# Retention and softmax attention layers with top-2 expert routing and channel mixing

A Trainium2 kernel in raw Bass, and a series of changes to it. Each change is traced through the code, then its result is given.

The kernel keeps the tokens of 8 batches in `X` as 16 tiles of 128 lanes and runs normalised attention, mixture-of-experts and channel-mixing stages over them. Each engine has its own program, and semaphores order the engines, with two halves of most buffers used in turn by parity. In a mixture-of-experts stage VectorE computes top-2 routing, SP stores the normalised tokens from `xn` into `kept`, and Pool gathers them into 39 slot tiles sorted by expert. TensorE, ScalarE and VectorE run the gated expert on each slot tile, Pool scatters the result into `back`, and SP fetches the two rows of each token into `yback` for VectorE to add to `X`. These DMAs signal their ends through `kept_done`, `gathered`, `scattered` and `fetched`.

## The inputs

The reference program's inputs, by name, type and shape:

~~~text
L0_attn_x: float32 [8, 256, 128]
L0_attn_Wq: float32 [128, 128]
L0_attn_bq: float32 [128]
L0_attn_Wk: float32 [128, 128]
L0_attn_bk: float32 [128]
L0_attn_Wv: float32 [128, 128]
L0_attn_bv: float32 [128]
L0_attn_Wo: float32 [128, 128]
L0_attn_bo: float32 [128]
L0_attn_gamma: float32 [128]
L0_attn_beta: float32 [128]
L0_ffn_gate_w: float32 [8, 128]
L0_ffn_w1: float32 [8, 128, 448]
L0_ffn_w3: float32 [8, 128, 448]
L0_ffn_w2: float32 [8, 448, 128]
L1_attn_Wq: float32 [128, 128]
L1_attn_bq: float32 [128]
L1_attn_Wk: float32 [128, 128]
L1_attn_bk: float32 [128]
L1_attn_Wv: float32 [128, 128]
L1_attn_bv: float32 [128]
L1_attn_Wo: float32 [128, 128]
L1_attn_bo: float32 [128]
L1_ffn_W_r: float32 [128, 128]
L1_ffn_W_k: float32 [128, 128]
L1_ffn_W_v: float32 [128, 128]
L1_ffn_mu_r: float32 [128]
L1_ffn_mu_k: float32 [128]
~~~

## The kernel

This version passes the check below. Parts that the changes do not touch are left out, as marked.

~~~python
from contextlib import ExitStack
import numpy as np
import concourse.bass as bass
from concourse import mybir
F32 = mybir.dt.float32
BF16 = mybir.dt.bfloat16
I32 = mybir.dt.int32
U32 = mybir.dt.uint32
ALU = mybir.AluOpType
ACT = mybir.ActivationFunctionType
AX_X = mybir.AxisListType.X
P = 128
B, S, D = 8, 256, 128
TILES = B * S // P
TPB = S // P
H = 16
HD = D // H
QH = P // 2
HG = 4
HR = H // HG
MW = HD * HR
E = 8
TOPK = 2
PAD = TILES // 2
PAIRS = TOPK * TILES
SLOT_TILES = (PAIRS * P + E * (P - 1)) // P
I = 448
NCH = 4
IC = I // NCH
DECAY = 0.95
EPS = 1e-5
SCALE = float(HD) ** -0.5
C_IDENT, C_MASK, C_BLOCK, C_QDECAY, C_HEAD, C_KDECAY, C_RANK = 0, 128, 256, 384, 512, 528, 529
C_BEFORE = C_RANK + E
C_LANE = C_BEFORE + P
C_TILE_ROWS = C_LANE + P
C_LOWER = C_TILE_ROWS + TILES
C_PAIR = C_LOWER + E * E
C_SPARE = C_PAIR + PAIRS
C_COLS = C_SPARE + SLOT_TILES
V_NAMES = ["L0_attn_bq", "L0_attn_bk", "L0_attn_bo", "L0_attn_gamma", "L0_attn_beta",
           "L1_attn_bq", "L1_attn_bk", "L1_ffn_mu_r", "L1_ffn_mu_k"]
R_NAMES = ["L0_attn_bv", "L0_attn_bk", "L1_attn_bv", "L1_attn_bo"]
W_NAMES = ["L0_attn_Wq", "L0_attn_Wk", "L0_attn_Wv", "L0_attn_Wo"]
WT_NAMES = ["L1_attn_Wq", "L1_attn_Wk", "L1_attn_Wv", "L1_attn_Wo", "L1_ffn_W_r", "L1_ffn_W_k", "L1_ffn_W_v"]
# ... lines 46 to 63 left out
LANE_PIECE = 8
KEEP = 4
ROUNDER = 1.5 * 2.0 ** 23
ds = bass.ds
def build(nc, io, out):
    with ExitStack() as ctx:
        def sb(name, shape, dt=F32):
            return ctx.enter_context(nc.sbuf_tensor(name, shape, dt))
        def sems(stage, names):
            return {n: ctx.enter_context(nc.semaphore(f"{stage}_{n}")) for n in names.split()}
        X = sb("X", [P, TILES, D])
# ... lines 75 to 77 left out
        rows = sb("rows", [P, len(R_NAMES), D])
        ones = sb("ones", [1, P])
        W = sb("W", [P, len(W_NAMES) + len(WT_NAMES), D])
        gateT = sb("gateT", [P, E])
# ... lines 82 to 110 left out
        LG = sb("LG", [P, TILES, E])
        rt = sb("rt", [P, 6, TILES, E])
        rs = sb("rs", [P, 8, TILES])
        all_ones = sb("all_ones", [P, P])
        run = sb("run", [P, 2, PAD + TILES, E])
        seat = sb("seat", [P, TILES, E])
        fill = sb("fill", [P, E, TILES])
        tri = sb("tri", [P, E, E])
        need = sb("need", [P, E])
        begin = sb("begin", [P, E])
        place = sb("place", [P, 4, PAIRS])
        own = sb("own", [1, 2, SLOT_TILES, E])
        expert_f = sb("expert_f", [1, SLOT_TILES])
        expert = sb("expert", [1, SLOT_TILES], I32)
        slot = sb("slot", [P, 6, SLOT_TILES])
        source = sb("source", [P, SLOT_TILES], U32)
        target = sb("target", [P, SLOT_TILES], U32)
        source_now = sb("source_now", [P, 2, 1], U32)
        target_now = sb("target_now", [P, 2, 1], U32)
        pool_turn = sb("pool_turn", [1, 2])
        xg = sb("xg", [P, 2, D])
        xs = sb("xs", [P, 2, P])
        sg = sb("sg", [P, 2, I])
        hb = sb("hb", [P, 2, I])
        hT = sb("hT", [IC, 2, NCH, P])
        ys = sb("ys", [P, 2, D])
        lane_of = att.rearrange("p n r g q -> p (n r g) q")[:, 0:PAIRS, :]
        claim = att.rearrange("p n r g q -> p (n r g q)")[:, PAIRS * P:PAIRS * (P + 2 * SLOT_TILES)].rearrange(
            "p (n k a) -> p n k a", k=2, a=SLOT_TILES)
        yback = Qm.rearrange("p n r g s -> p (n r g s)")[:, 0:PAIRS * D].rearrange("p (k t d) -> p k t d", k=TOPK, d=D)
        spare = Qm.rearrange("p n r g s -> p (n r g s)")[:, PAIRS * D:]
        mixed = spare[:, 0:8 * S].rearrange("p (n k s) -> p n k s", n=2, s=S)
        rgate = spare[:, 8 * S:10 * S].rearrange("p (n s) -> p n s", n=2)
        kact = spare[:, 10 * S:14 * S].rearrange("p (n k s) -> p n k s", n=2, s=S)
        rv = spare[:, 14 * S:16 * S].rearrange("p (n s) -> p n s", n=2)
        ps = ctx.enter_context(nc.psum_tensor("ps", [P, 8, 512], F32))
# ... lines 147 to 159 left out
        def vec(name):
            n = V_NAMES.index(name)
            return vecs[:, n:n + 1]
        def row(name):
            return rows[:, R_NAMES.index(name), :]
        def w(name):
            return W[:, (W_NAMES + WT_NAMES).index(name), :]
        ld = sems("load", "const x small w moe")
        su = sems("setup", "zeros consts stats")
        final = sems("final", "stored")
        nm = sems("norm", "mean var root newton ready")
        norm_names = "xn xnT xT x_done stats "
        MO = {n: sems(n, norm_names + "lg lgT sum") for n in ("moe1", "moe2")}
        me = sems("moe", "rt exp both count claim lanes slots expert source target "
                  "source_now target_now xg_ps xs gu sg h hT_ps hT y ys")
        kept_done, gathered, scattered = ([ctx.enter_context(nc.semaphore(f"{n}{par}")) for par in range(2)]
                                          for n in ("kept_done", "gathered", "scattered"))
        turned = [ctx.enter_context(nc.semaphore(f"turned{k}")) for k in range(2)]
        fetched = [ctx.enter_context(nc.semaphore(f"fetched{n}")) for n in range(TILES // KEEP)]
        RW = {n: sems(n, norm_names + "shift mix rk rgate krelu kact v rv") for n in ("rwkv1", "rwkv2")}
        attn_names = norm_names + "qk_ps v_ps q k qm vm sc at av oT yps "
        AT = {"attn0": sems("attn0", attn_names + "vfull kd qd st_ps st ymv ym yvar gm_ps gm dev gv_ps gv groot grs ab yn ynT"),
              "attn1": sems("attn1", attn_names + "sc16 hmax mx sub ex den rden at_pool")}
        def batches(eng, front, heavy, tail):
            def turn(i):
                front(i * 2 + 2, 0)
                heavy(i * 2 + 1, 1)
                tail(i * 2, 0)
                front(i * 2 + 3, 1)
                heavy(i * 2 + 2, 0)
                tail(i * 2 + 1, 1)
            front(0, 0)
            front(1, 1)
            heavy(0, 0)
            turn(0)
            with eng.Fori(1, B // 2 - 1) as i:
                turn(i)
            heavy(B - 1, 1)
            tail(B - 2, 0)
            tail(B - 1, 1)
        def nothing(b, par):
            pass
        def after(eng, sem, value):
            if not isinstance(value, int) or value > 0:
                eng.wait_ge(sem, value)
        def two_before(eng, sem, b, each=1):
            after(eng, sem, (b - 1) * each)
        def norm_vector(dve, turn, before):
            dve.wait_ge(*before)
# ... lines 209 to 211 left out
            dve.wait_ge(nm["mean"], turn * 6 + 3)
            nc.vector.tensor_scalar(mean[:, :], nrm[:, 3, :], 0.5, None, ALU.mult).then_inc(nm["mean"], 1)
            nc.vector.scalar_tensor_tensor(nrm[:, 4, :], nrm[:, 4, :], 0.25, nrm[:, 4, :], ALU.mult,
                                           ALU.mult).then_inc(nm["mean"], 1)
            nc.vector.tensor_scalar(nrm[:, 5, :], nrm[:, 5, :], 1.0 / D, EPS, ALU.mult, ALU.add).then_inc(nm["mean"], 1)
            dve.wait_ge(nm["mean"], turn * 6 + 6)
            nc.vector.tensor_tensor(nrm[:, 0, :], nrm[:, 4, :], nrm[:, 5, :], ALU.add).then_inc(nm["var"], 1)
            dve.wait_ge(nm["root"], turn + 1)
            nc.vector.reciprocal(nrm[:, 2, :], nrm[:, 1, :]).then_inc(nm["newton"], 1)
            dve.wait_ge(nm["newton"], turn * 4 + 1)
            nc.vector.tensor_tensor(nrm[:, 3, :], nrm[:, 2, :], nrm[:, 2, :], ALU.mult).then_inc(nm["newton"], 1)
            dve.wait_ge(nm["newton"], turn * 4 + 2)
            nc.vector.tensor_tensor(nrm[:, 3, :], nrm[:, 3, :], nrm[:, 0, :], ALU.mult).then_inc(nm["newton"], 1)
            dve.wait_ge(nm["newton"], turn * 4 + 3)
            nc.vector.tensor_scalar(nrm[:, 3, :], nrm[:, 3, :], -0.5, 1.5, ALU.mult, ALU.add).then_inc(nm["newton"], 1)
            dve.wait_ge(nm["newton"], turn * 4 + 4)
            nc.vector.tensor_tensor(nrm[:, 2, :], nrm[:, 2, :], nrm[:, 3, :], ALU.mult).then_inc(nm["ready"], 1)
            dve.wait_ge(nm["ready"], turn + 1)
        def norm_scalar(act, turn):
            act.wait_ge(nm["var"], turn + 1)
            nc.scalar.activation(nrm[:, 1, :], nrm[:, 0, :], ACT.Sqrt).then_inc(nm["root"], 1)
        def front_vector(dve, s, b, par, m=None):
            two_before(dve, s["xnT"], b)
            if m is not None:
                after(dve, kept_done[par], m * 16 * B // 2 + (b - par) * 8)
            for j in range(TPB):
                t = b * TPB + j
                nc.vector.tensor_scalar(xn[:, par, j, :], X[:, t, :], mean[:, ds(t, 1)], nrm[:, 2, ds(t, 1)],
                                        ALU.subtract, ALU.mult).then_inc(s["xn"], 1)
        def front_tensor(pe, s, b, par, bank=0):
            pe.wait_ge(s["xn"], b * TPB + TPB)
            after(pe, s["xT"], b)
            nc.tensor.transpose(ps[:, bank, 0:P], xn[:, par, 0, :], ident)
            nc.tensor.transpose(ps[:, bank, P:S], xn[:, par, 1, :], ident).then_inc(s["xnT"], 1)
        def front_scalar(act, s, b, par, bank=0):
            act.wait_ge(s["xnT"], b + 1)
            nc.scalar.copy(xT[:, par, 1:S + 1], ps[:, bank, 0:S]).then_inc(s["xT"], 1)
        def tile_stats(dve, s, t, updates):
            if updates is not None:
                dve.wait_ge(s["x_done"], updates)
            nc.vector.bn_stats(bn[:, t, :], X[:, t, :]).then_inc(s["stats"], 1)
        def update_batch(dve, s, b, src, stats=True):
            tiles = X[:, ds(b * TPB, TPB), :]
            nc.vector.tensor_tensor(tiles, tiles, src.rearrange("p (j d) -> p j d", j=TPB),
                                    ALU.add).then_inc(s["x_done"], 1)
            if stats:
                for j in range(TPB):
                    tile_stats(dve, s, b * TPB + j, b + 1)
        ROUTE_STEPS = 44
        ROUTE_DIFF = 12
        def moe_front_vector(dve, s, m, turn, before):
            norm_vector(dve, turn, before)
            def tail(b, par):
                dve.wait_ge(s["lg"], b + 1)
                nc.vector.tensor_copy(LG[:, ds(b * TPB, TPB), :],
                                      ps[:, 2 + par, 0:TPB * E].rearrange("p (j e) -> p j e", j=TPB)).then_inc(s["lgT"], 1)
            batches(dve, lambda b, par: front_vector(dve, s, b, par, m), nothing, tail)
            dve.wait_ge(s["lgT"], B)
            step = [0]
            def link(ins):
                step[0] += 1
                ins.then_inc(me["rt"], 1)
                dve.wait_ge(me["rt"], m * ROUTE_STEPS + step[0])
            def wide(n):
                return rs[:, n, :].unsqueeze(2).broadcast_to([P, TILES, E])
            ranks = rank.unsqueeze(1).broadcast_to([P, TILES, E])
            v = nc.vector
            for k, src in ((0, LG[:, :, :]), (1, rt[:, 2])):
                link(v.tensor_reduce(rs[:, k, :], src, AX_X, ALU.max))
                link(v.tensor_tensor(rt[:, 0], src, wide(k), ALU.is_equal))
                link(v.tensor_tensor(rt[:, 1], rt[:, 0], ranks, ALU.mult))
                link(v.tensor_reduce(rs[:, 2, :], rt[:, 1], AX_X, ALU.max))
                link(v.tensor_tensor(rt[:, 3 + k], rt[:, 1], wide(2), ALU.is_equal))
                if k == 0:
                    link(v.scalar_tensor_tensor(rt[:, 2], rt[:, 3], -3.0e38, LG[:, :, :], ALU.mult, ALU.add))
            link(v.tensor_tensor(rs[:, 3, :], rs[:, 1, :], rs[:, 0, :], ALU.subtract))
            assert step[0] == ROUTE_DIFF
            v.tensor_tensor(rt[:, 5], rt[:, 3], rt[:, 4], ALU.add).then_inc(me["both"], 1)
            dve.wait_ge(me["exp"], m + 1)
            link(v.tensor_scalar(rs[:, 5, :], rs[:, 4, :], 1.0, None, ALU.add))
            link(v.reciprocal(rs[:, 6, :], rs[:, 5, :]))
            link(v.tensor_tensor(rs[:, 7, :], rs[:, 6, :], rs[:, 4, :], ALU.mult))
            dve.wait_ge(me["count"], m + 1)
            link(v.tensor_copy(run[:, 0, PAD:, :], ps[:, 1, 0:TILES * E].rearrange("p (t e) -> p t e", e=E)))
# ... lines 296 to 308 left out
            link(v.scalar_tensor_tensor(seat[:, :, :], begin[:, :].unsqueeze(1).broadcast_to([P, TILES, E]), float(P),
                                        seat[:, :, :], ALU.mult, ALU.add))
            for k in range(TOPK):
                link(v.tensor_tensor(rt[:, k], rt[:, 3 + k], seat[:, :, :], ALU.mult))
            link(v.tensor_reduce(place[:, 0, :], rt[:, 0:TOPK].rearrange("p k t e -> p (k t) e"), AX_X, ALU.add))
            link(v.tensor_scalar(place[:, 1, :], place[:, 0, :], 1.0 / P, -0.5 + 0.5 / P, ALU.mult, ALU.add))
            link(v.tensor_scalar(place[:, 1, :], place[:, 1, :], ROUNDER, None, ALU.add))
            link(v.tensor_scalar(place[:, 2, :], place[:, 1, :], ROUNDER, None, ALU.subtract))
            link(v.scalar_tensor_tensor(place[:, 3, :], place[:, 2, :], -float(P), place[:, 0, :], ALU.mult, ALU.add))
            tiles_of = [P, PAIRS, SLOT_TILES]
            link(v.tensor_tensor(claim[:, :, 0, :], place[:, 2, :].unsqueeze(2).broadcast_to(tiles_of),
                                 lane[:, 0:SLOT_TILES].unsqueeze(1).broadcast_to(tiles_of), ALU.is_equal))
            link(v.tensor_tensor(claim[:, :, 1, :], rs[:, 6:8, :].rearrange("p k t -> p (k t)").unsqueeze(2).broadcast_to(tiles_of),
# ... lines 322 to 337 left out
            link(v.tensor_scalar(slot[:, 3, :], slot[:, 3, :], -1.0, 0.0, ALU.add, ALU.max))
            v.tensor_copy(source[:, :], slot[:, 3, :]).then_inc(me["source"], 1)
            link(v.tensor_scalar(slot[:, 4, :], slot[:, 0, :], 0.5, None, ALU.is_lt))
            link(v.tensor_tensor(slot[:, 4, :], slot[:, 4, :], spare_row, ALU.mult))
            link(v.scalar_tensor_tensor(slot[:, 5, :], slot[:, 0, :], -1.0, slot[:, 4, :], ALU.add, ALU.add))
            v.tensor_copy(target[:, :], slot[:, 5, :]).then_inc(me["target"], 1)
            assert step[0] == ROUTE_STEPS
        def moe_front_scalar(act, s, m, turn):
            norm_scalar(act, turn)
            def front(b, par):
                two_before(act, s["lg"], b)
                front_scalar(act, s, b, par)
            batches(act, front, nothing, nothing)
            act.wait_ge(me["rt"], m * ROUTE_STEPS + ROUTE_DIFF)
            nc.scalar.activation(rs[:, 4, :], rs[:, 3, :], ACT.Exp).then_inc(me["exp"], 1)
        def moe_front_tensor(pe, s, before):
            pe.wait_ge(*before)
            def heavy(b, par):
                pe.wait_ge(s["xT"], b + 1)
                two_before(pe, s["lgT"], b)
                nc.tensor.matmul(ps[:, 2 + par, 0:E], xT[:, par, 1:P + 1], gateT[:, :], start=True, stop=True)
                nc.tensor.matmul(ps[:, 2 + par, E:2 * E], xT[:, par, P + 1:S + 1], gateT[:, :],
                                 start=True, stop=True).then_inc(s["lg"], 1)
            batches(pe, lambda b, par: front_tensor(pe, s, b, par), heavy, nothing)
        def dispatch_tensor(pe, s, m):
            pe.wait_ge(me["both"], m + 1)
            pe.wait_ge(s["xT"], B)
            taken = rt[:, 5].rearrange("p t e -> p (t e)")
# ... lines 366 to 375 left out
        def keep_tokens(sp, s, kept):
            for b in range(B):
                sp.wait_ge(s["xn"], (b + 1) * TPB)
                sp.dma_start(kept[b * S:(b + 1) * S, :].rearrange("(t p) d -> p t d", p=P),
                             xn[:, b % 2]).then_inc(kept_done[b % 2], 16)
        def slot_tiles(eng, step, drain, peel=1, spare=0):
            end = (SLOT_TILES - spare) // 2
            for n in range(2 * peel):
                step(n, n % 2)
            with eng.Fori(peel, end) as i:
                step(i * 2, 0)
                step(i * 2 + 1, 1)
            for n in range(end * 2, SLOT_TILES):
                step(n, n % 2)
            drain()
        def there(n, back):
            return not isinstance(n, int) or n >= back
        def moved(n, par, m):
            return m * 16 * ((SLOT_TILES + 1 - par) // 2) + (n - par + 2) * 8
        def after_moved(eng, sem, n, par, m):
            if not isinstance(n, int) or n >= 0:
                eng.wait_ge(sem[par], moved(n, par, m))
        AHEAD = 3
        BEHIND = 5
        def moe_pool(pool, s, m, kept, back):
            for par in range(2):
                pool.wait_ge(kept_done[par], (m + 1) * 16 * B // 2)
            pool.wait_ge(me["source"], m + 1)
            pool.wait_ge(me["target"], m + 1)
            def wait_taken(k, n):
                after(pool, turned[k], m * SLOT_TILES + n)
                nc.gpsimd.tensor_tensor(pool_turn[:, k:k + 1], ones[:, 0:1], ones[:, 0:1], ALU.add).then_inc(turned[k], 1)
            def gather(n, par):
                after(pool, me["xg_ps"], m * SLOT_TILES + n - 1)
                pool.wait_ge(me["source_now"], m * SLOT_TILES + n + 1)
                wait_taken(0, n)
                nc.gpsimd.indirect_dma_start(xg[:, par, :], None, kept,
                                             bass.IndirectOffsetOnAxis(ap=source_now[:, par, :], axis=0)).then_inc(gathered[par], 16)
            def scatter(n, par):
                pool.wait_ge(me["target_now"], m * SLOT_TILES + n + 1)
                pool.wait_ge(me["ys"], m * SLOT_TILES + n + 1)
                wait_taken(1, n)
                nc.gpsimd.indirect_dma_start(back, bass.IndirectOffsetOnAxis(ap=target_now[:, par, :], axis=0),
                                             ys[:, par, :], None).then_inc(scattered[par], 16)
            def step(n, par):
                gather(n, par)
                if there(n, BEHIND):
                    scatter(n - BEHIND, 1 - par)
            def drain():
                for n in range(SLOT_TILES - BEHIND, SLOT_TILES):
                    scatter(n, n % 2)
            slot_tiles(pool, step, drain, peel=3)
        def moe_tensor(pe, m):
            pe.wait_ge(me["expert"], m + 1)
            pe.wait_ge(me["source"], m + 1)
            def expert_of(n):
                return pe.value_load(expert[0:1, ds(n, 1)], min_val=0, max_val=E - 1)
            def turn_tokens(n, par):
                pe.wait_ge(gathered[par], moved(n, par, m))
                after(pe, me["xs"], m * SLOT_TILES + n)
                nc.tensor.transpose(ps[:, 7, 0:P], xg[:, par, :], ident).then_inc(me["xg_ps"], 1)
            def gate_up(n, par):
                e = expert_of(n)
                pe.wait_ge(me["xs"], m * SLOT_TILES + n + 1)
                after(pe, me["h"], m * SLOT_TILES + n - 1)
                nc.tensor.matmul(ps[:, 2 * par, 0:I], xs[:, par, :], W1[:, e, :], start=True, stop=True)
                nc.tensor.matmul(ps[:, 2 * par + 1, 0:I], xs[:, par, :], W3[:, e, :], start=True,
                                 stop=True).then_inc(me["gu"], 1)
            def turn_hidden(n, par):
                pe.wait_ge(me["h"], m * SLOT_TILES + n + 1)
                after(pe, me["hT"], m * SLOT_TILES + n - 1)
                for c in range(NCH):
                    last = nc.tensor.transpose(ps[0:IC, 4 + par, c * P:(c + 1) * P],
                                               hb[:, par, c * IC:(c + 1) * IC], ident)
                last.then_inc(me["hT_ps"], 1)
            def down(n, par):
                e = expert_of(n)
                pe.wait_ge(me["hT"], m * SLOT_TILES + n + 1)
                after(pe, me["ys"], m * SLOT_TILES + n)
                for c in range(NCH):
                    last = nc.tensor.matmul(ps[:, 6, 0:D], hT[:, par, c, :], W2[:, e, c, :],
                                            start=(c == 0), stop=(c == NCH - 1))
                last.then_inc(me["y"], 1)
            def step(n, par):
                if isinstance(n, int) and n == 0:
                    turn_tokens(0, 0)
                gate_up(n, par)
                if not isinstance(n, int) or n + 1 < SLOT_TILES:
                    turn_tokens(n + 1, 1 - par)
                if there(n, 1):
                    turn_hidden(n - 1, 1 - par)
                if there(n, 2):
                    down(n - 2, par)
            def drain():
                n = SLOT_TILES
                turn_hidden(n - 1, (n - 1) % 2)
                down(n - 2, n % 2)
                down(n - 1, (n - 1) % 2)
            slot_tiles(pe, step, drain, peel=2)
        def moe_scalar(act, m):
            def silu(n, par):
                act.wait_ge(me["gu"], m * SLOT_TILES + n + 1)
                after(act, me["h"], m * SLOT_TILES + n - 1)
                nc.scalar.activation(sg[:, par, :], ps[:, 2 * par, 0:I], ACT.Silu).then_inc(me["sg"], 1)
            def evict_hidden(n, par):
                act.wait_ge(me["hT_ps"], m * SLOT_TILES + n + 1)
                after(act, me["y"], m * SLOT_TILES + n - 1)
                nc.scalar.copy(hT[:, par].rearrange("p c t -> p (c t)"), ps[0:IC, 4 + par, :]).then_inc(me["hT"], 1)
            def evict_output(n, par):
                act.wait_ge(me["y"], m * SLOT_TILES + n + 1)
                after_moved(act, scattered, n - 2, par, m)
                nc.scalar.mul(ys[:, par, :], ps[:, 6, 0:D], 0.5).then_inc(me["ys"], 1)
            def step(n, par):
                silu(n, par)
                if there(n, 1):
                    evict_hidden(n - 1, 1 - par)
                if there(n, 2):
                    evict_output(n - 2, par)
            def drain():
                n = SLOT_TILES
                evict_hidden(n - 1, (n - 1) % 2)
                evict_output(n - 2, n % 2)
                evict_output(n - 1, (n - 1) % 2)
            slot_tiles(act, step, drain, peel=2)
        def moe_vector(dve, s, m):
            def evict_tokens(n, par):
                dve.wait_ge(me["xg_ps"], m * SLOT_TILES + n + 1)
                nc.vector.tensor_copy(xs[:, par, :], ps[:, 7, 0:P]).then_inc(me["xs"], 1)
            def hidden(n, par):
                dve.wait_ge(me["sg"], m * SLOT_TILES + n + 1)
                after(dve, me["hT_ps"], m * SLOT_TILES + n - 1)
                nc.vector.scalar_tensor_tensor(hb[:, par, :], sg[:, par, :], slot[:, 1, ds(n, 1)],
                                               ps[:, 2 * par + 1, 0:I], ALU.mult, ALU.mult).then_inc(me["h"], 1)
            def index_source(n, par):
                after_moved(dve, gathered, n - 2, par, m)
                nc.vector.tensor_copy(source_now[:, par, :], source[:, ds(n, 1)]).then_inc(me["source_now"], 1)
            def index_target(n, par):
                after_moved(dve, scattered, n - 2, par, m)
                nc.vector.tensor_copy(target_now[:, par, :], target[:, ds(n, 1)]).then_inc(me["target_now"], 1)
            def step(n, par):
                if isinstance(n, int) and n == 0:
                    for k in range(AHEAD):
                        index_source(k, k % 2)
                    evict_tokens(0, 0)
                if not isinstance(n, int) or n + 1 < SLOT_TILES:
                    evict_tokens(n + 1, 1 - par)
                hidden(n, par)
                if not isinstance(n, int) or n + AHEAD < SLOT_TILES:
                    index_source(n + AHEAD, 1 - par)
                if there(n, 2):
                    index_target(n - 2, par)
            def drain():
                for n in range(SLOT_TILES - 2, SLOT_TILES):
                    index_target(n, n % 2)
            slot_tiles(dve, step, drain, peel=2, spare=AHEAD)
            for n in range(0, TILES, KEEP):
                dve.wait_ge(fetched[n // KEEP], 16 * TOPK * (m + 1))
                both = yback[:, :, n:n + KEEP, :]
                nc.vector.tensor_tensor(both[:, 0], both[:, 0], both[:, 1], ALU.add).then_inc(s["sum"], 1)
                dve.wait_ge(s["sum"], n // KEEP + 1)
                nc.vector.tensor_tensor(X[:, n:n + KEEP, :], X[:, n:n + KEEP, :], both[:, 0], ALU.add).then_inc(s["x_done"], 1)
                for t in range(n, n + KEEP):
                    tile_stats(dve, s, t, n // KEEP + 1)
        def fetch_outputs(sp, s, m, back):
            for n in (SLOT_TILES - 2, SLOT_TILES - 1):
                sp.wait_ge(scattered[n % 2], moved(n, n % 2, m))
            by_token = back[0:PAIRS * P, :].rearrange("(k t p) d -> p k t d", k=TOPK, p=P)
            for n in range(0, TILES, KEEP):
                for k in range(TOPK):
                    sp.dma_start(yback[:, k, n:n + KEEP, :], by_token[:, k, n:n + KEEP, :]).then_inc(fetched[n // KEEP], 16)
        def rwkv_vector(dve, s, turn, before, stats):
            norm_vector(dve, turn, before)
            def heavy(b, par):
                dve.wait_ge(s["xT"], b + 1)
                two_before(dve, s["rk"], b)
                for k in range(2):
                    nc.vector.tensor_scalar(mixed[:, par, 2 + k, :], xT[:, par, 0:S], omu[:, k:k + 1], None,
                                            ALU.mult).then_inc(s["shift"], 1)
                dve.wait_ge(s["shift"], b * 2 + 2)
                for k, mu in ((0, "L1_ffn_mu_r"), (1, "L1_ffn_mu_k")):
                    nc.vector.scalar_tensor_tensor(mixed[:, par, k, :], xT[:, par, 1:S + 1], vec(mu),
                                                   mixed[:, par, 2 + k, :], ALU.mult, ALU.add).then_inc(s["mix"], 1)
            def tail(b, par):
                dve.wait_ge(s["v"], b + 1)
                dve.wait_ge(s["rgate"], b + 1)
# ... lines 561 to 563 left out
                update_batch(dve, s, b, rv[:, par, :], stats)
            batches(dve, lambda b, par: front_vector(dve, s, b, par), heavy, tail)
        def rwkv_scalar(act, s, turn):
            norm_scalar(act, turn)
            def front(b, par):
                two_before(act, s["mix"], b, 2)
                front_scalar(act, s, b, par)
            def heavy(b, par):
                act.wait_ge(s["rk"], b + 1)
                two_before(act, s["rv"], b)
                nc.scalar.activation(rgate[:, par, :], ps[:, 2 + par, 0:S], ACT.Sigmoid).then_inc(s["rgate"], 1)
                two_before(act, s["v"], b)
                nc.scalar.activation(kact[:, par, 0, :], ps[:, 4 + par, 0:S], ACT.Relu).then_inc(s["krelu"], 1)
                act.wait_ge(s["krelu"], b + 1)
                nc.scalar.activation(kact[:, par, 1, :], kact[:, par, 0, :], ACT.Square).then_inc(s["kact"], 1)
            batches(act, front, heavy, nothing)
        def rwkv_tensor(pe, s, before):
            pe.wait_ge(*before)
            def heavy(b, par):
                pe.wait_ge(s["mix"], b * 2 + 2)
                two_before(pe, s["kact"], b)
                for j in range(TPB):
                    nc.tensor.matmul(ps[:, 2 + par, j * P:(j + 1) * P], mixed[:, par, 0, j * P:(j + 1) * P],
                                     w("L1_ffn_W_r"), start=True, stop=True)
                nc.tensor.matmul(ps[:, 4 + par, 0:S], w("L1_ffn_W_k"), mixed[:, par, 1, :], start=True,
                                 stop=True).then_inc(s["rk"], 1)
            def tail(b, par):
                pe.wait_ge(s["kact"], b + 1)
                for j in range(TPB):
                    last = nc.tensor.matmul(ps[:, 6 + par, j * P:(j + 1) * P], kact[:, par, 1, j * P:(j + 1) * P],
                                            w("L1_ffn_W_v"), start=True, stop=True)
                last.then_inc(s["v"], 1)
            batches(pe, lambda b, par: front_tensor(pe, s, b, par), heavy, tail)
        UNITS = {"L0_attn_": TPB, "L1_attn_": TPB * TPB}
        NBUF = 4
# ... lines 599 to 607 left out
        def has(b, back):
            return not isinstance(b, int) or b >= back
        def attn_tokens_tensor(pe, s, l, b, par):
            after(pe, s["vm"], b * TPB)
            if l == L0:
                after(pe, s["vfull"], b)
                after(pe, s["kd"], b)
            front_tensor(pe, s, b, par, 2)
        def attn_qk_tensor(pe, s, l, b, par):
            pe.wait_ge(s["xT"], b + 1)
            after(pe, s["q"], b)
            after(pe, s["k"], b)
            x = xT[:, par, 1:S + 1]
            nc.tensor.matmul(ps[:, 1, 0:S], w(l + "Wq"), x, start=True, stop=True)
            nc.tensor.matmul(ps[:, 1, S:2 * S], w(l + "Wk"), x, start=True, stop=True).then_inc(s["qk_ps"], 1)
# ... lines 623 to 630 left out
        def attn_tokens_scalar(act, s, b, par):
            two_before(act, s["v_ps"], b)
            front_scalar(act, s, b, par, 2)
# ... lines 634 to 641 left out
        def attn_out_scalar(act, s, l, b, par):
            act.wait_ge(s["av"], b * UNITS[l] + UNITS[l])
            two_before(act, s["yps"], b)
            nc.scalar.copy(oT[:, par, :], ps[:, 7, 0:S]).then_inc(s["oT"], 1)
        def queries_by_head(pool, s, l, b, par, parts):
            pool.wait_ge(s["q"], b + 1)
            two_before(pool, s["sc"], b, UNITS[l] * HR)
            for r in parts:
# ... lines 650 to 676 left out
            def state(b, par):
                after(pe, s["oT"], b)
                pe.wait_ge(s["kd"], b + 1)
                pe.wait_ge(s["vfull"], b + 1)
                nc.tensor.matmul(ps[:, 7, S:S + P], Kd[:, par, :], Vfull[:, par, :], start=True,
                                 stop=True).then_inc(s["st_ps"], 1)
# ... lines 683 to 691 left out
            def output(b, par):
                pe.wait_ge(s["oT"], b + 1)
                after(pe, s["x_done"], b)
                nc.tensor.matmul(ps[:, 0, 0:S], w(L0 + "Wo"), oT[:, par, :], start=True, stop=True).then_inc(s["yps"], 1)
            def head_mean(b):
                pe.wait_ge(s["ym"], b + 1)
                nc.tensor.matmul(ps[:, 0, S:S + 1], block_avg[:, :], gst[:, 2:3], start=True, stop=True).then_inc(s["gm_ps"], 1)
            def head_variance(b):
                pe.wait_ge(s["dev"], b + 1)
                nc.tensor.matmul(ps[:, 0, S:S + 1], block_avg[:, :], gst[:, 4:5], start=True, stop=True).then_inc(s["gv_ps"], 1)
            def turn_output(b):
                pe.wait_ge(s["yn"], b + 1)
                nc.tensor.transpose(ps[:, 0, 0:P], yT[:, 0:P], ident)
                nc.tensor.transpose(ps[:, 0, P:S], yT[:, P:S], ident).then_inc(s["ynT"], 1)
            def prologue():
                pe.wait_ge(*before)
                attn_tokens_tensor(pe, s, L0, 0, 0)
                attn_qk_tensor(pe, s, L0, 0, 0)
                attn_v_tensor(pe, s, L0, 0, 0)
            def body(b, par, last):
                def scores(u, r):
                    pe.wait_ge(s["qm"], b * HR + r + 1)
                    pe.wait_ge(s["k"], b + 1)
                    after(pe, s["at"], (b * TPB + u - 1) * HR + r + 1)
                    nc.tensor.matmul(ps[:, 3 + r, :], kT[:, par, u * P:(u + 1) * P],
                                     Qm[:, par, r, :, u * P:(u + 1) * P], start=True, stop=True).then_inc(s["sc"], 1)
# ... lines 718 to 751 left out
        def attn0_scalar(act, s, turn):
            norm_scalar(act, turn)
            def root(b):
                act.wait_ge(s["gv"], b + 1)
                nc.scalar.activation(gst[:, 6:7], gst[:, 5:6], ACT.Sqrt).then_inc(s["groot"], 1)
            def prologue():
                attn_tokens_scalar(act, s, 0, 0)
                attn_qk_scalar(act, s, L0, 0, 0)
# ... lines 760 to 767 left out
            def epilogue():
                attn_out_scalar(act, s, L0, B - 1, 1)
                root(B - 1)
            overlapped(act, prologue, body, epilogue)
        def attn0_pool(pool, s):
            def body(b, par, last):
                if not last:
                    queries_by_head(pool, s, L0, b + 1, 1 - par, range(HR))
            overlapped(pool, lambda: queries_by_head(pool, s, L0, 0, 0, range(HR)), body, lambda: None)
        def attn0_vector(dve, s, turn, before):
# ... lines 778 to 780 left out
            def weights(b, par, u, r):
                n = b * TPB + u
                dve.wait_ge(s["sc"], n * HR + r + 1)
                after(dve, s["av"], n - NBUF + 1)
                v.tensor_tensor(att[:, 2 * par + u, r], ps[:, 3 + r, :].rearrange("p (g q) -> p g q", g=HG),
                                decay_mask.unsqueeze(1).broadcast_to([P, HG, P]), ALU.mult).then_inc(s["at"], 1)
# ... lines 787 to 799 left out
            def deviation(b):
                dve.wait_ge(s["gm_ps"], b + 1)
                v.tensor_tensor(col[3], col[2], ps[:, 0, S:S + 1], ALU.subtract).then_inc(s["gm"], 1)
                dve.wait_ge(s["gm"], b + 1)
                dve.wait_ge(s["yvar"], b + 1)
                v.scalar_tensor_tensor(col[4], col[3], col[3], col[1], ALU.mult, ALU.add).then_inc(s["dev"], 1)
            def scale_output(b):
                dve.wait_ge(s["gv_ps"], b + 1)
                v.tensor_scalar(col[5], ps[:, 0, S:S + 1], EPS, None, ALU.add).then_inc(s["gv"], 1)
                v.scalar_tensor_tensor(col[9], col[0], -0.5, col[3], ALU.mult, ALU.add).then_inc(s["ab"], 1)
                dve.wait_ge(s["groot"], b + 1)
# ... lines 811 to 817 left out
            def update(b):
                dve.wait_ge(s["ynT"], b + 1)
                update_batch(dve, s, b, ps[:, 0, 0:S])
            def prologue():
                front_vector(dve, s, 0, 0)
                values_vector(dve, s, L0, 0, 0)
# ... lines 824 to 849 left out
            def epilogue():
                update(B - 2)
                channel_stats(B - 1)
                deviation(B - 1)
                scale_output(B - 1)
                update(B - 1)
            overlapped(dve, prologue, body, epilogue)
        L1 = "L1_attn_"
        NU = UNITS[L1]
        DVE_PARTS = 1
        POOL_PARTS = HR - DVE_PARTS
# ... lines 861 to 878 left out
            def prologue():
                pe.wait_ge(*before)
                attn_tokens_tensor(pe, s, L1, 0, 0)
                attn_qk_tensor(pe, s, L1, 0, 0)
                attn_v_tensor(pe, s, L1, 0, 0)
# ... lines 884 to 893 left out
            def subtract(n, half):
                pe.wait_ge(s["mx"], n * 2 + half + 1)
                for k in range(2):
                    nc.tensor.matmul(ps[:, 3 + 2 * half + k, :], minus_i[:, :],
                                     amax[:, half, :].unsqueeze(1).broadcast_to([P, 2 * HG, QH]),
                                     start=False, stop=True, skip_group_check=True).then_inc(s["sub"], 1)
# ... lines 900 to 919 left out
            def epilogue():
                subtract(B * NU - 1, 1)
                values(B - 1, 1, 2)
                values(B - 1, 1, 3)
                output(B - 1, 1)
            overlapped(pe, prologue, body, epilogue)
        def attn1_scalar(act, s, turn):
            norm_scalar(act, turn)
            def prologue():
                attn_tokens_scalar(act, s, 0, 0)
                attn_qk_scalar(act, s, L1, 0, 0)
            def round_scores(n, half):
                after(act, s["mx"], n * 2 + half - 1)
                for k in range(2):
                    act.wait_ge(s["sc"], n * HR + 2 * half + k + 1)
                    nc.scalar.copy(sc16[:, half, k, :], ps[:, 3 + 2 * half + k, :]).then_inc(s["sc16"], 1)
# ... lines 936 to 956 left out
            def epilogue():
                exponentials(B * NU - 1, NBUF - 1, 1)
                attn_out_scalar(act, s, L1, B - 1, 1)
            overlapped(act, prologue, body, epilogue)
        def attn1_pool(pool, s):
            def normalise(b, u):
                pool.wait_ge(s["rden"], b * NU + u + 1)
                for r in range(DVE_PARTS, HR):
                    nc.gpsimd.tensor_tensor(att[:, u, r], att[:, u, r], rden[:, u % 2, :].unsqueeze(1).broadcast_to([P, HG, P]),
                                            ALU.mult).then_inc(s["at_pool"], 1)
# ... lines 967 to 989 left out
            def sum_heads(n, u, half):
                dve.wait_ge(s["ex"], n * HR + 2 * half + 2)
                v.tensor_reduce(den[:, u % 2, half * QH:(half + 1) * QH],
                                att[:, u, :, :, half * QH:(half + 1) * QH].rearrange("p r g q -> p q (r g)"), AX_X,
                                ALU.add).then_inc(s["den"], 1)
            def invert(n, u):
                dve.wait_ge(s["den"], n * 2 + 2)
                after(dve, s["at_pool"], (n - 1) * POOL_PARTS)
                v.reciprocal(rden[:, u % 2, :], den[:, u % 2, :]).then_inc(s["rden"], 1)
            def normalise(n, u):
                dve.wait_ge(s["rden"], n + 1)
                for r in range(DVE_PARTS):
                    v.tensor_tensor(att[:, u, r], att[:, u, r], rden[:, u % 2, :].unsqueeze(1).broadcast_to([P, HG, P]),
                                    ALU.mult).then_inc(s["at"], 1)
            def update(b):
                dve.wait_ge(s["yps"], b + 1)
                update_batch(dve, s, b, ps[:, 0, 0:S])
            def prologue():
                front_vector(dve, s, 0, 0)
                values_vector(dve, s, L1, 0, 0)
# ... lines 1010 to 1038 left out
        kept = [nc.dram_tensor(f"kept{n}", (TILES * P, D), F32, kind="Internal").ap() for n in range(2)]
        back = [nc.dram_tensor(f"back{n}", ((PAIRS + SLOT_TILES) * P, D), F32, kind="Internal").ap() for n in range(2)]
        block = ctx.enter_context(nc.Block())
        @block.sync
        def _(sp):
# ... lines 1044 to 1055 left out
            for b in range(B):
                sp.wait_ge(rwkv2["x_done"], b + 1)
                sp.dma_start(out[b].rearrange("(t p) d -> p t d", p=P),
                             X[:, b * TPB:(b + 1) * TPB, :]).then_inc(final["stored"], 16)
            sp.wait_ge(final["stored"], 16 * B)
        @block.gpsimd
        def _(pool):
            nc.gpsimd.memset(ones[:, :], 1.0)
            nc.gpsimd.memset(all_ones[:, :], 1.0)
            nc.gpsimd.memset(run[:, :, 0:PAD, :], 0.0)
            nc.gpsimd.memset(xT[:, :, 0:1], 0.0)
            nc.gpsimd.memset(Vm[:, :, :, :, :], 0.0).then_inc(su["zeros"], 1)
            moe_pool(pool, moe1, 0, kept[0], back[0])
            attn0_pool(pool, attn0)
# ... lines 1070 to 1072 left out
        def _(dve):
# ... lines 1074 to 1078 left out
            dve.wait_ge(ld["small"], 32)
            nc.vector.tensor_scalar(bk_decay[:, :], row(L0 + "bk"), k_decay, None, ALU.mult).then_inc(su["consts"], 1)
            dve.wait_ge(su["consts"], 1)
            for t in range(TILES):
# ... lines 1083 to 1122 left out
def kernel(**inputs):
# ... lines 1124 to 1139 left out
    io = {n: nc.dram_tensor(f"in_{n}", v.shape, mybir.dt.from_np(v.dtype), kind="ExternalInput").ap()
          for n, v in arrays.items()}
    out = nc.dram_tensor("out_0", (B, S, D), F32, kind="ExternalOutput").ap()
# ... lines 1143 to 1146 left out
~~~

## The check

Each version is built for the chip and then run in the instruction-level simulator with its race detector on. The run must end, and the outputs must be finite and agree with the reference within bounds. A version can fail by a data race (a PSUM bank conflict among them), a semaphore race, a deadlock, NaN or inf, wrong values, a read of memory that it has not written, or a refusal by the build. The simulator fills memory that was never written with NaN and refuses most reads of bytes that still belong to an earlier tile.

## Change 1, to the kernel above

~~~diff
--- before.py
+++ after.py
@@ -230,10 +230,10 @@
         def norm_scalar(act, turn):
             act.wait_ge(nm["var"], turn + 1)
             nc.scalar.activation(nrm[:, 1, :], nrm[:, 0, :], ACT.Sqrt).then_inc(nm["root"], 1)
-        def front_vector(dve, s, b, par, m=None):
+        def front_vector(dve, s, b, par):
             two_before(dve, s["xnT"], b)
-            if m is not None:
-                after(dve, kept_done[par], m * 16 * B // 2 + (b - par) * 8)
+            if "xn_out" in s:
+                two_before(dve, s["xn_out"], b, 16)
             for j in range(TPB):
                 t = b * TPB + j
                 nc.vector.tensor_scalar(xn[:, par, j, :], X[:, t, :], mean[:, ds(t, 1)], nrm[:, 2, ds(t, 1)],
@@ -265,7 +265,7 @@
                 dve.wait_ge(s["lg"], b + 1)
                 nc.vector.tensor_copy(LG[:, ds(b * TPB, TPB), :],
                                       ps[:, 2 + par, 0:TPB * E].rearrange("p (j e) -> p j e", j=TPB)).then_inc(s["lgT"], 1)
-            batches(dve, lambda b, par: front_vector(dve, s, b, par, m), nothing, tail)
+            batches(dve, lambda b, par: front_vector(dve, s, b, par), nothing, tail)
             dve.wait_ge(s["lgT"], B)
             step = [0]
             def link(ins):
~~~

The change drops the `kept_done` wait from `front_vector` and its `m` argument, and adds a wait on `xn_out` for stages whose `s` holds that name. Two things are to be checked: whether every `keep_tokens` DMA has finished reading `xn[:, b % 2]` before `front_vector` rewrites that half, and whether the `s` that `moe_front_vector` passes to `front_vector` holds an `xn_out` semaphore.

`keep_tokens` runs on SP. For batch 0 it waits for `s["xn"]` >= 2 and starts a DMA that reads half 0 of `xn`; the DMA signals its end only by `.then_inc(kept_done[b % 2], 16)`. On VectorE, `batches` issues `front(0, 0)`, `front(1, 1)` and then, inside `turn(0)`, batch 2 with parity 0, which writes half 0 again. Its first line, `two_before(dve, s["xnT"], b)`, waits for `xnT` >= 1. That increment comes from batch 0's second transpose in `front_tensor`. It shows that TensorE has read half 0 and says nothing about the DMA.

The MoE `s` comes from `MO`, whose names are `norm_names + "lg lgT sum"`: `xn xnT xT x_done stats lg lgT sum`. The test `if "xn_out" in s:` is decided in Python while the kernel is built. It is false, so no wait is emitted.

VectorE therefore overwrites half 0 for batch 2 with nothing waited for on `kept_done[0]`, while the DMA of batch 0 can still be reading it. Rows of `kept` can then hold the wrong tokens.

Verdict: it fails with a data race.

Result: the version failed with a data race.

~~~text
RaceCondition: Single-core race (core 0)
WRITE(xn) without proper synchronization with prior op READ(xn) that updates kept_done0 to 16, but this WRITE only waited on kept_done0 >= 0. The prior op is SDMA packets on HWDGE queue of SP (qSPDynamicHW) engines 0,1,2,3,4,5,6,7,8,9,10,11,12,13,14,15 (#10 on engine 0).
Prior Instruction I-63 :  SP DMACopy wait:S[moe1_xn]>=2 out=[dt.float32@kept0_set:[[128, 128], [16384, 2], [1, 128]]] in=[dt.float32@xn_set:[[512, 128], [128, 2], [1, 128]]] queue=qSPDynamicHW mode=Copy oob_is_err=True cce_op=AluOpType.bypass single_packet=False ant_dge_precooked=True  update:S[kept_done0]+=16
[cut]
~~~

## Change 2, to the kernel above

~~~diff
--- before.py
+++ after.py
@@ -504,8 +504,7 @@
             def hidden(n, par):
                 dve.wait_ge(me["sg"], m * SLOT_TILES + n + 1)
                 after(dve, me["hT_ps"], m * SLOT_TILES + n - 1)
-                nc.vector.scalar_tensor_tensor(hb[:, par, :], sg[:, par, :], slot[:, 1, ds(n, 1)],
-                                               ps[:, 2 * par + 1, 0:I], ALU.mult, ALU.mult).then_inc(me["h"], 1)
+                nc.vector.tensor_tensor(hb[:, par, :], sg[:, par, :], ps[:, 2 * par + 1, 0:I], ALU.mult).then_inc(me["h"], 1)
             def index_source(n, par):
                 after_moved(dve, gathered, n - 2, par, m)
                 nc.vector.tensor_copy(source_now[:, par, :], source[:, ds(n, 1)]).then_inc(me["source_now"], 1)
@@ -530,12 +529,14 @@
             slot_tiles(dve, step, drain, peel=2, spare=AHEAD)
             for n in range(0, TILES, KEEP):
                 dve.wait_ge(fetched[n // KEEP], 16 * TOPK * (m + 1))
-                both = yback[:, :, n:n + KEEP, :]
-                nc.vector.tensor_tensor(both[:, 0], both[:, 0], both[:, 1], ALU.add).then_inc(s["sum"], 1)
-                dve.wait_ge(s["sum"], n // KEEP + 1)
-                nc.vector.tensor_tensor(X[:, n:n + KEEP, :], X[:, n:n + KEEP, :], both[:, 0], ALU.add).then_inc(s["x_done"], 1)
+                for k in range(TOPK):
+                    for t in range(n, n + KEEP):
+                        if k:
+                            dve.wait_ge(s["x_done"], n * TOPK + t - n + 1)
+                        nc.vector.scalar_tensor_tensor(X[:, t, :], yback[:, k, t, :], rs[:, 6 + k, t:t + 1], X[:, t, :],
+                                                       ALU.mult, ALU.add).then_inc(s["x_done"], 1)
                 for t in range(n, n + KEEP):
-                    tile_stats(dve, s, t, n // KEEP + 1)
+                    tile_stats(dve, s, t, n * TOPK + KEEP + t - n + 1)
         def fetch_outputs(sp, s, m, back):
             for n in (SLOT_TILES - 2, SLOT_TILES - 1):
                 sp.wait_ge(scattered[n % 2], moved(n, n % 2, m))
~~~

The change takes the routing weight out of `hidden` and applies it, one token tile and choice at a time, when `yback` is added into `X`. Two things are to be checked: whether `rs[:, 6 + k, t:t + 1]` holds the weight that `slot[:, 1, ds(n, 1)]` gave the same pair, and whether every wait on the MoE `x_done` counts the update it needs.

`rs[:, 6, :]` is the reciprocal of one plus the exponential, and `rs[:, 7, :]` is that times the exponential: the weights of choices 0 and 1. `claim[:, :, 1, :]` takes them as `rs[:, 6:8, :].rearrange("p k t -> p (k t)")`, and `place` numbers pairs `(k t)` too. `fetch_outputs` views `back` as `"(k t p) d -> p k t d"`, so `yback[:, k, t, :]` belongs with `rs[:, 6 + k, t:t + 1]`. The weight is one number per token row, and the transpose, `down` and the 0.5 in `evict_output` are linear in `hb`, so it can be applied after them.

Each group of four tiles adds 2 x 4 = 8 to `x_done`, so `n * TOPK` updates precede group n. For n = 4 and t = 5 the k = 0 update is number 8 + 2 = 10, and the k = 1 update waits for 10. That one is number 8 + 4 + 2 = 14, and `tile_stats` waits for 14. Both sums into a tile are ordered, and the statistics read the finished tile.

Verdict: it passes the check.

Result: the version passed the check.

## Change 3, to the kernel above

~~~diff
--- before.py
+++ after.py
@@ -127,7 +127,7 @@
         target = sb("target", [P, SLOT_TILES], U32)
         source_now = sb("source_now", [P, 2, 1], U32)
         target_now = sb("target_now", [P, 2, 1], U32)
-        pool_turn = sb("pool_turn", [1, 2])
+        pool_turn = sb("pool_turn", [1, 1])
         xg = sb("xg", [P, 2, D])
         xs = sb("xs", [P, 2, P])
         sg = sb("sg", [P, 2, I])
@@ -174,7 +174,6 @@
                   "source_now target_now xg_ps xs gu sg h hT_ps hT y ys")
         kept_done, gathered, scattered = ([ctx.enter_context(nc.semaphore(f"{n}{par}")) for par in range(2)]
                                           for n in ("kept_done", "gathered", "scattered"))
-        turned = [ctx.enter_context(nc.semaphore(f"turned{k}")) for k in range(2)]
         fetched = [ctx.enter_context(nc.semaphore(f"fetched{n}")) for n in range(TILES // KEEP)]
         RW = {n: sems(n, norm_names + "shift mix rk rgate krelu kact v rv") for n in ("rwkv1", "rwkv2")}
         attn_names = norm_names + "qk_ps v_ps q k qm vm sc at av oT yps "
@@ -402,19 +401,18 @@
                 pool.wait_ge(kept_done[par], (m + 1) * 16 * B // 2)
             pool.wait_ge(me["source"], m + 1)
             pool.wait_ge(me["target"], m + 1)
-            def wait_taken(k, n):
-                after(pool, turned[k], m * SLOT_TILES + n)
-                nc.gpsimd.tensor_tensor(pool_turn[:, k:k + 1], ones[:, 0:1], ones[:, 0:1], ALU.add).then_inc(turned[k], 1)
+            def wait_taken():
+                nc.gpsimd.tensor_tensor(pool_turn[:, :], ones[:, 0:1], ones[:, 0:1], ALU.add)
             def gather(n, par):
                 after(pool, me["xg_ps"], m * SLOT_TILES + n - 1)
                 pool.wait_ge(me["source_now"], m * SLOT_TILES + n + 1)
-                wait_taken(0, n)
+                wait_taken()
                 nc.gpsimd.indirect_dma_start(xg[:, par, :], None, kept,
                                              bass.IndirectOffsetOnAxis(ap=source_now[:, par, :], axis=0)).then_inc(gathered[par], 16)
             def scatter(n, par):
                 pool.wait_ge(me["target_now"], m * SLOT_TILES + n + 1)
                 pool.wait_ge(me["ys"], m * SLOT_TILES + n + 1)
-                wait_taken(1, n)
+                wait_taken()
                 nc.gpsimd.indirect_dma_start(back, bass.IndirectOffsetOnAxis(ap=target_now[:, par, :], axis=0),
                                              ys[:, par, :], None).then_inc(scattered[par], 16)
             def step(n, par):
~~~

The change removes the `turned` semaphores and has every `wait_taken` add write the same single element of `pool_turn`. Two things are to be checked: whether successive Pool writes of `pool_turn[:, :]` are ordered against each other, and whether each `indirect_dma_start` in `gather` and `scatter` is still held until the waits before its `wait_taken` are met.

Each `wait_taken()` writes `pool_turn[:, :]`, one element, with no `.then_inc` and no wait on an earlier add. Since `BEHIND = 5`, Pool's first two adds belong to `gather(0, 0)` and `gather(1, 1)`. Gather 1 waits for `source_now` >= 2; its `xg_ps` value is 0, for which `after` emits nothing. `source_now` reaches 2 through `index_source(1, 1)`, where n - 2 is -1 and `after_moved` emits nothing either. So no wait ahead of the second add depends on the first. The GPSIMD page of the Trainium skill states that a Pool instruction's completion gates what waits on its semaphore and does not hold back the next Pool instruction. No semaphore wait orders the two writes of one element.

The second place is unharmed: the waits and the add still stand ahead of `indirect_dma_start` on Pool's FIFO queue. Every add stores 1.0 + 1.0, so a chip would hold the same bytes in either order. What is broken is the check's rule against unordered writes.

Verdict: it fails with a data race.

Result: the version failed with a data race.

~~~text
RaceCondition: Single-core race (core 0)
WRITE(pool_turn) without proper synchronization with prior op WRITE(pool_turn) which is Pool instruction #11, but this WRITE is only synchronized with Pool instructions through #9.
Prior Instruction I-143 :  PL TensorTensor wait:S[moe_source_now]>=1 out=[dt.float32@pool_turn_set:[[1, 1], [1, 1]]] in=[dt.float32@ones_set:[[128, 1], [1, 1]], dt.float32@ones_set:[[128, 1], [1, 1]]] op=AluOpType.add 
Current Instruction I-148 :  PL TensorTensor wait:S[moe_source_now]>=2 out=[dt.float32@pool_turn_set:[[1, 1], [1, 1]]] in=[dt.float32@ones_set:[[128, 1], [1, 1]], dt.float32@ones_set:[[128, 1], [1, 1]]] op=AluOpType.add 
~~~

## Change 4, to the kernel above

~~~diff
--- before.py
+++ after.py
@@ -127,7 +127,7 @@
         target = sb("target", [P, SLOT_TILES], U32)
         source_now = sb("source_now", [P, 2, 1], U32)
         target_now = sb("target_now", [P, 2, 1], U32)
-        pool_turn = sb("pool_turn", [1, 2])
+        pool_turn = sb("pool_turn", [1, 4])
         xg = sb("xg", [P, 2, D])
         xs = sb("xs", [P, 2, P])
         sg = sb("sg", [P, 2, I])
@@ -174,7 +174,6 @@
                   "source_now target_now xg_ps xs gu sg h hT_ps hT y ys")
         kept_done, gathered, scattered = ([ctx.enter_context(nc.semaphore(f"{n}{par}")) for par in range(2)]
                                           for n in ("kept_done", "gathered", "scattered"))
-        turned = [ctx.enter_context(nc.semaphore(f"turned{k}")) for k in range(2)]
         fetched = [ctx.enter_context(nc.semaphore(f"fetched{n}")) for n in range(TILES // KEEP)]
         RW = {n: sems(n, norm_names + "shift mix rk rgate krelu kact v rv") for n in ("rwkv1", "rwkv2")}
         attn_names = norm_names + "qk_ps v_ps q k qm vm sc at av oT yps "
@@ -402,19 +401,18 @@
                 pool.wait_ge(kept_done[par], (m + 1) * 16 * B // 2)
             pool.wait_ge(me["source"], m + 1)
             pool.wait_ge(me["target"], m + 1)
-            def wait_taken(k, n):
-                after(pool, turned[k], m * SLOT_TILES + n)
-                nc.gpsimd.tensor_tensor(pool_turn[:, k:k + 1], ones[:, 0:1], ones[:, 0:1], ALU.add).then_inc(turned[k], 1)
+            def wait_taken(place):
+                nc.gpsimd.tensor_tensor(pool_turn[:, place:place + 1], ones[:, 0:1], ones[:, 0:1], ALU.add)
             def gather(n, par):
                 after(pool, me["xg_ps"], m * SLOT_TILES + n - 1)
                 pool.wait_ge(me["source_now"], m * SLOT_TILES + n + 1)
-                wait_taken(0, n)
+                wait_taken(par)
                 nc.gpsimd.indirect_dma_start(xg[:, par, :], None, kept,
                                              bass.IndirectOffsetOnAxis(ap=source_now[:, par, :], axis=0)).then_inc(gathered[par], 16)
             def scatter(n, par):
                 pool.wait_ge(me["target_now"], m * SLOT_TILES + n + 1)
                 pool.wait_ge(me["ys"], m * SLOT_TILES + n + 1)
-                wait_taken(1, n)
+                wait_taken(2 + par)
                 nc.gpsimd.indirect_dma_start(back, bass.IndirectOffsetOnAxis(ap=target_now[:, par, :], axis=0),
                                              ys[:, par, :], None).then_inc(scattered[par], 16)
             def step(n, par):
~~~

The change removes the `turned` semaphores and gives the `wait_taken` adds four elements of `pool_turn`, chosen by gather or scatter and by parity. Two things are to be checked: whether each write of a `pool_turn` element is ordered after the previous write of that element, and whether each `indirect_dma_start` is still held until the waits before its `wait_taken` are met.

A gather writes column `par` and a scatter column `2 + par`, so a column returns every second tile. Column 0 is written in `gather(0, 0)` and next in `gather(2, 0)`. The latter waits for `xg_ps` >= 1, raised by `turn_tokens(0, 0)`, and for `source_now` >= 3, raised by `index_source(2, 0)`. Both of those wait for `gathered[0]` >= 16, since `moved(0, 0, 0)` is 2 * 8. That value shows that the DMA of gather 0 has landed.

The add of gather 0 increments no semaphore, and its DMA waits on nothing from it. By the GPSIMD page of the Trainium skill, a Pool instruction's completion does not hold back the next one, so the DMA issued behind the add does not prove the add complete. No semaphore wait orders the second write of column 0 after the first.

Each `indirect_dma_start` still stands behind its waits and its add on Pool's FIFO queue, so the second place holds. Every add stores 1.0 + 1.0, so a chip would be unharmed; the check's rule against unordered writes is broken.

Verdict: it fails with a data race.

Result: the version failed with a data race.

~~~text
RaceCondition: Single-core race (core 0)
WRITE(pool_turn) without proper synchronization with prior op WRITE(pool_turn) which is Pool instruction #11, but this WRITE is only synchronized with Pool instructions through #9.
Prior Instruction I-143 :  PL TensorTensor wait:S[moe_source_now]>=1 out=[dt.float32@pool_turn_set:[[4, 1], [1, 1]]] in=[dt.float32@ones_set:[[128, 1], [1, 1]], dt.float32@ones_set:[[128, 1], [1, 1]]] op=AluOpType.add 
Current Instruction I-154 :  PL TensorTensor wait:S[moe_source_now]>=3 out=[dt.float32@pool_turn_set:[[4, 1], [1, 1]]] in=[dt.float32@ones_set:[[128, 1], [1, 1]], dt.float32@ones_set:[[128, 1], [1, 1]]] op=AluOpType.add 
~~~

## Change 5, to the kernel above

~~~diff
--- before.py
+++ after.py
@@ -401,7 +401,6 @@
             for par in range(2):
                 pool.wait_ge(kept_done[par], (m + 1) * 16 * B // 2)
             pool.wait_ge(me["source"], m + 1)
-            pool.wait_ge(me["target"], m + 1)
             def wait_taken(k, n):
                 after(pool, turned[k], m * SLOT_TILES + n)
                 nc.gpsimd.tensor_tensor(pool_turn[:, k:k + 1], ones[:, 0:1], ones[:, 0:1], ALU.add).then_inc(turned[k], 1)
~~~

The change removes the wait on `me["target"]` that `moe_pool` makes before its first gather. Two things are to be checked: whether the `tensor_copy` that writes `target` is ordered before the read of `target` in `index_target`, and whether each `scatter` reads `target_now[:, par, :]` only after `index_target` has filled it for that tile.

`target` is written by VectorE, in `v.tensor_copy(target[:, :], slot[:, 5, :])`, and read by VectorE, in `index_target`; Pool's `gather` and `scatter` do not touch it. `index_target(0, 0)` first comes at step 2 of `moe_vector`. Ahead of it stand six `index_source` copies, four `evict_tokens` and three `hidden`: 13 VectorE operations. The VectorE page of the Trainium skill states that one intervening operation already removes the stale read after a write. There is a semaphore chain too: `index_source(2, 0)` waits for `gathered[0]` >= 16, that gather waits for `source_now` >= 1, and `index_source(0, 0)`, behind the copy of `target` on VectorE's FIFO queue, raises it.

`scatter(n, par)` reads `target_now[:, par, :]` after `me["target_now"]` >= `m * SLOT_TILES + n + 1`. `index_target` adds one per tile: 37 from steps 2 to 38 and 2 from `drain`, 39 in all, so that count means tile n is filled. Refilling a half waits on `scattered` for n - 2, which is 16 for n = 2. Both reads stay ordered.

Verdict: it passes the check.

Result: the version passed the check.
